# A change to a kernel

A Trainium2 kernel in raw Bass. Each change is traced through the code before it is run; then its result is given, and at the end why.

## The inputs

From the reference program:

~~~python
kernel_name = 'mk_gnn_preln_d1_gnn_r8_e1dc40'
_drawn_inputs = setup_inputs
def setup_inputs(seed: int=0):
    np.random.seed(seed)
    _w = jnp.asarray
    def _rec_inputs():
        import jax
        import jax.numpy as jnp
        _gk = jax.random.key(seed)
        x = -0.000202 + 1 * jax.random.normal(jax.random.fold_in(_gk, 1), (12500, 128), jnp.float32)
        src = jax.random.randint(jax.random.fold_in(_gk, 2), (200000,), 0, 12500, jnp.int32)
        dst = jax.random.randint(jax.random.fold_in(_gk, 3), (200000,), 0, 12500, jnp.int32)
        _o = jnp.argsort(dst, stable=True)
        src = src[_o]
        dst = dst[_o]
        edge_attr_128 = -8.16379e-05 + 0.999858 * jax.random.normal(jax.random.fold_in(_gk, 12), (200000, 128), jnp.float32)
        edge_weight = jax.random.uniform(jax.random.fold_in(_gk, 13), (200000,), jnp.float32, 0.0, 0.999998)
        return (x, src, dst, edge_attr_128, edge_weight)
    x, src, dst, edge_attr_128, edge_weight = _rec_inputs()
    def _L0_gnn_setup():
        import jax, jax.numpy as jnp
        import numpy as np
        N_NODES = 6250
        N_EDGES = 100000
        D = 128
        EPS = 1e-12
        key = jax.random.key(seed)
        ks = jax.random.split(key, 12)
        s = 1.0 / np.sqrt(D)
        return {'node_features': jax.random.normal(ks[0], (N_NODES, D), jnp.float32), 'edge_features': jax.random.normal(ks[1], (N_EDGES, D), jnp.float32), 'src': jax.random.randint(ks[2], (N_EDGES,), 0, N_NODES, jnp.int32), 'dst': jax.random.randint(ks[3], (N_EDGES,), 0, N_NODES, jnp.int32), 'edge_weight_raw': jax.random.uniform(ks[4], (N_EDGES,), jnp.float32), 'W_pool': jax.random.normal(ks[5], (D, D), jnp.float32) * s, 'b_pool': jnp.zeros((D,), jnp.float32), 'W1_self': jax.random.normal(ks[6], (D, D), jnp.float32) * s, 'W1_neigh': jax.random.normal(ks[7], (D, D), jnp.float32) * s, 'b1': jnp.zeros((D,), jnp.float32), 'W2_self': jax.random.normal(ks[8], (D, D), jnp.float32) * s, 'W2_neigh': jax.random.normal(ks[9], (D, D), jnp.float32) * s, 'b2': jnp.zeros((D,), jnp.float32)}
    _L0_gnn_all = _L0_gnn_setup()
    _L0_gnn_in = {k: v for k, v in _L0_gnn_all.items() if k in ('W_pool', 'b_pool', 'W1_self', 'W1_neigh', 'b1', 'W2_self', 'W2_neigh', 'b2')}
    del _L0_gnn_all
    return {'x': x, 'src': src, 'dst': dst, 'edge_attr_128': edge_attr_128, 'edge_weight': edge_weight, 'L0_gnn_W_pool': _L0_gnn_in['W_pool'], 'L0_gnn_b_pool': _L0_gnn_in['b_pool'], 'L0_gnn_W1_self': _L0_gnn_in['W1_self'], 'L0_gnn_W1_neigh': _L0_gnn_in['W1_neigh'], 'L0_gnn_b1': _L0_gnn_in['b1'], 'L0_gnn_W2_self': _L0_gnn_in['W2_self'], 'L0_gnn_W2_neigh': _L0_gnn_in['W2_neigh'], 'L0_gnn_b2': _L0_gnn_in['b2']}
def setup_inputs(seed=0):
    import zlib
    import numpy as np
    out = dict(_drawn_inputs(seed))
    spreads = {'L0_gnn_b_pool': (0.0, 0.8), 'L0_gnn_b1': (0.0, 0.8), 'L0_gnn_b2': (0.0, 0.1)}
    factors = {'edge_weight': 8.0, 'L0_gnn_W_pool': 8.0, 'L0_gnn_W1_neigh': 8.0, 'L0_gnn_W2_neigh': 8.0}
    for name, (base, spread) in spreads.items():
        noise = np.random.default_rng([zlib.crc32(name.encode()), seed]).standard_normal(out[name].shape)
        drawn = base * np.exp(spread * noise) if base else spread * noise
        out[name] = jnp.asarray(drawn.astype(out[name].dtype))
    for name, factor in factors.items():
        out[name] = (out[name] * factor).astype(out[name].dtype)
    return out
~~~

## The kernel

This version passes the check below. Parts that the changes do not touch are left out, as marked.

~~~python
from contextlib import ExitStack
import concourse.bass as bass
from concourse import mybir
P = 128
D = 128
N = 12500
E = 200000
NT = 98
NP = NT * P
TS = 1563
EP = TS * P
T = 16
NB = (TS + T - 1) // T
# ... lines 14 to 19 stand in the diff
K = 88
LOADS = [1, 1, 2, 4, 5, 6, 6]
# ... lines 22 to 31 stand in the diff
ACT = mybir.ActivationFunctionType
F32 = mybir.dt.float32
BF16 = mybir.dt.bfloat16
I32 = mybir.dt.int32
def tiles_of(g):
    if g >= NGR:
        return range(NGR * GT + (g - NGR) * GT, NGR * GT + (g - NGR + 1) * GT)
    return range(g * GT, min(g * GT + GT, NT))
def steps_of(b):
    return range(b * T, min(b * T + T, TS))
def hist_of(b):
    return [k for k in (2 * (b - H0), 2 * (b - H0) + 1) if 0 <= k < NB]
def build(nc, x, src, dstx, ew, w_pool, b_pool, w1s, w1n, b1, w2s, w2n, b2, out):
    feat = nc.dram_tensor("feat_tab", (NP, D), F32).ap()
    htab = nc.dram_tensor("h_tab", (NP, D), F32).ap()
    scan1 = nc.dram_tensor("scan1", (EP, RW), F32).ap()
    scan2 = nc.dram_tensor("scan2", (EP, D), F32).ap()
    with ExitStack() as ctx:
        def sb(name, shape, dt=F32):
            return ctx.enter_context(nc.sbuf_tensor(name, shape, dt))
        def ps(name, shape, dt=F32):
            return ctx.enter_context(nc.psum_tensor(name, shape, dt))
        def sem(name):
            return ctx.enter_context(nc.semaphore(name))
        A = sb("A", [P, NT, D])
        G = sb("G", [P, NG, D])
        S = sb("S", [P, NS, T, RW])
        TMP = S[:, NS - 1, :, :].rearrange("p t d -> p (t d)")[:, 0:TS]
        SRC = sb("SRC", [P, TS], I32)
        nh, nl = T * NT, T * P
        CP = sb("CP", [P, nh + nl])
        CUR = CP[:, 0:TS].bitcast(I32)
        PRV = CP[:, nh:nh + TS].bitcast(I32)
        HI = CP[:, 0:nh].bitcast(BF16).rearrange("p (k t n) -> p k t n", k=2, t=T)
        LO = CP[:, nh:nh + nl].bitcast(BF16).rearrange("p (k t n) -> p k t n", k=2, t=T)
        EW = sb("EW", [P, TS])
        M = sb("M", [P, TS])
        C = sb("C", [P, TS])
        WS = sb("WS", [P, TS])
        HB = sb("HB", [P, TS], BF16)
        LB = sb("LB", [P, TS], BF16)
        U = sb("U", [P, K * D])
        XR = U[:, :].rearrange("p (k d) -> p k d", d=D)
        at = [0]
        def part(*shape):
            n = 1
            for k in shape:
                n *= k
            at[0] += n
            assert at[0] <= K * D
            v = U[:, at[0] - n:at[0]]
            return v.rearrange("p (a b c) -> p a b c", b=shape[1], c=shape[2])
        NR = part(NRS, GT, RW)
        NTT = part(2, GT, P)
        RST = part(3, GT, D)
        X = part(3, GT, D)
        BB = sb("BB", [P, D])
        F = sb("F", [P, 3, GT, D])
        FR = sb("FR", [P, RW])
        CX = sb("CX", [P, P + 1])
        W = sb("W", [P, 5, D])
        BR = sb("BR", [1, 2, D])
        ident = sb("ident", [P, P])
# ... lines 95 to 101 stand in the diff
        cnt = sb("cnt", [P, 1])
        q = sb("q", [P, 1], I32)
        ac = sb("ac", [P, 1])
        eqf = sb("eqf", [P, 1])
        dg = sb("dg", [P, 2, P])
        abc = sb("abc", [P, P])
        cbc = sb("cbc", [P, P])
        cwx = sb("cwx", [P, P + 1])
# ... lines 110 to 115 stand in the diff
        rstd = sb("rstd", [P, NGX * GT])
        nmr = sb("nmr", [P, NGX * GT])
        deg = sb("deg", [P, NT])
        tot = sb("tot", [P, NT])
        inc = sb("inc", [P, NT])
        ef = sb("ef", [P, NT])
        eidx = sb("eidx", [P, NT], I32)
        has = sb("has", [P, NT])
        rdeg = sb("rdeg", [P, NT])
        sc1 = sb("sc1", [P, NT])
        sc2 = sb("sc2", [P, NT])
        ss = sb("ss", [P, NT])
        nr = sb("nr", [P, NT])
        rn = sb("rn", [P, NT])
        pT = [ps(f"pT{i}", [P, GT, P]) for i in range(2)]
        pM = [ps(f"pM{i}", [P, GT, D]) for i in range(2)]
        pH = ps("pH", [P, 512])
        pR = [ps(f"pR{i}", [P, 512]) for i in range(2)]
        pC = ps("pC", [P, 512])
        s_w = sem("s_w")
        s_b = sem("s_b")
        s_bb = sem("s_bb")
        s_srcx = sem("s_srcx")
        s_src = sem("s_src")
        s_dst = sem("s_dst")
        s_ew = sem("s_ew")
        s_cst = sem("s_cst")
        s_x = [sem(f"s_x{i}") for i in range(len(LOADS))]
        s_add = sem("s_add")
        s_var = sem("s_var")
        s_sq = sem("s_sq")
        s_st = sem("s_st")
        s_norm = sem("s_norm")
        s_tp = sem("s_tp")
        s_h0 = sem("s_h0")
        s_pm = sem("s_pm")
        s_feat = sem("s_feat")
        s_fst = [sem(f"s_fst{i}") for i in range(3)]
        s_v = sem("s_v")
        s_dg = sem("s_dg")
# ... lines 156 to 164 stand in the diff
        s_hc = sem("s_hc")
        s_cum = sem("s_cum")
        s_e = sem("s_e")
        s_rp = sem("s_rp")
        s_rc = sem("s_rc")
        s_lt = sem("s_lt")
        s_cx = sem("s_cx")
        s_cp = sem("s_cp")
        s_fg = sem("s_fg")
        s_ff = sem("s_ff")
        s_fs = sem("s_fs")
        s_n = [sem(f"s_n{i}") for i in range(NRS * GT)]
        s_sc = sem("s_sc")
        s_mt = sem("s_mt")
        s_nt = sem("s_nt")
        s_mm = sem("s_mm")
        s_rst = sem("s_rst")
        s_ssq = sem("s_ssq")
        s_nsq = sem("s_nsq")
        s_rn = sem("s_rn")
        s_hn = sem("s_hn")
        s_hst = [sem(f"s_hst{i}") for i in range(3)]
        s_qt = sem("s_qt")
        s_qh = sem("s_qh")
        s_qp = sem("s_qp")
        s_qc = sem("s_qc")
        s_x2 = [sem(f"s_xx{i}") for i in range(3)]
        s_y = sem("s_y")
        s_ost = [sem(f"s_ost{i}") for i in range(3)]
        def rows(tab, g):
            n = len(tiles_of(g))
            return tab[g * GT * P:(g * GT + n) * P, :].rearrange("(j p) d -> p j d", p=P)
        def uses(slot, n, of):
            return len(range(slot, of, n))
        def all_done(eng, sems, of, times=1):
            for i, s in enumerate(sems):
                eng.wait_ge(s, 16 * uses(i, len(sems), of) * times)
# ... lines 202 to 207 stand in the diff
            return A[:, g * GT:g * GT + len(tiles_of(g)), :]
        def turned(g):
            return F[:, g % 3, :, :] if g >= NGR else raw(g)
        def projected(g):
            return raw(g) if g >= NGR else F[:, g % 3, 0:len(tiles_of(g)), :]
# ... lines 213 to 219 stand in the diff
        @block.sync
        def _(sp):
            def load_x(g):
                sp.dma_start(X[:, g % 3, 0:len(tiles_of(g)), :], rows(x, g)).then_inc(s_x2[g % 3], 16)
            sp.dma_start(SRC[:, 0:K], src[:, 0:K]).then_inc(s_srcx, 16)
            g = 0
            for i, n in enumerate(LOADS):
                a, c = g * GT, min((g + n) * GT, NT)
                sp.dma_start(A[:, a:c, :], x[a * P:c * P, :].rearrange("(j p) d -> p j d", p=P)).then_inc(s_x[i], 16)
                g += n
                if i == 1:
                    sp.dma_start(W[:, 0, :], w_pool).then_inc(s_w, 16)
                    sp.dma_start(BB[:, :], b_pool.rearrange("(a d) -> a d", a=1).to_broadcast([P, D])).then_inc(s_bb, 16)
                if i == 3:
                    sp.dma_start(SRC[:, K:TS], src[:, K:TS]).then_inc(s_src, 16)
                    sp.dma_start(CUR[:, :], dstx[1:EP + 1].rearrange("(p t) -> p t", p=P)).then_inc(s_dst, 16)
                    sp.dma_start(PRV[:, :], dstx[0:EP].rearrange("(p t) -> p t", p=P)).then_inc(s_dst, 16)
                    sp.dma_start(EW[:, :], ew.rearrange("(p t) -> p t", p=P)).then_inc(s_ew, 16)
            for i, b in enumerate((b1, b2)):
                sp.dma_start(BR[:, i, :], b.rearrange("(a d) -> a d", a=1)).then_inc(s_b, 16)
            for i, w in enumerate((w1s, w1n, w2s, w2n)):
                sp.dma_start(W[:, i + 1, :], w).then_inc(s_b, 16)
            for g in range(NGR):
                sp.wait_ge(s_feat, g + 1)
                sp.dma_start(rows(feat, g), F[:, g % 3, 0:len(tiles_of(g)), :]).then_inc(s_fst[g % 3], 16)
            def store_blocks(phase):
                w = RW if phase == 0 else D
                tab = (scan1 if phase == 0 else scan2).rearrange("(p t) d -> p t d", p=P)
                for b in range(NB):
                    r = steps_of(b)
                    sp.wait_ge(s_cmb, phase * TS + r[-1] + 1)
                    if phase == 0:
                        sp.wait_ge(s_wc, b + 1)
                    sp.dma_start(tab[:, r[0]:r[-1] + 1, :], S[:, b % NS, 0:len(r), 0:w])\
                        .then_inc(s_sst[b % NS], 16)
            store_blocks(0)
            for g in range(NGR):
                sp.wait_ge(s_hn, g + 1)
                sp.dma_start(rows(htab, g), A[:, g * GT:g * GT + len(tiles_of(g)), :])\
# ... lines 259 to 262 left out
            for g in range(NGR):
                sp.wait_ge(s_y, g + 1)
                sp.dma_start(rows(out, g), F[:, g % 3, 0:len(tiles_of(g)), :]).then_inc(s_ost[g % 3], 16)
                if g + 3 < NGR:
                    load_x(g + 3)
            all_done(sp, s_ost, NGR)
        @block.gpsimd
        def _(pool):
            pool.memset(ident[:, :], 0.0).then_inc(s_cst, 1)
            pool.memset(ones[:, :], 1.0).then_inc(s_cst, 1)
            pool.memset(upper[:, :], 1.0).then_inc(s_cst, 1)
            pool.iota(iot[:, :], pattern=[[1, P]], base=0, channel_multiplier=0).then_inc(s_cst, 1)
            pool.iota(qi[:, :], pattern=[[0, 1]], base=-1, channel_multiplier=TS).then_inc(s_cst, 1)
            pool.wait_ge(s_cst, 5)
            pool.affine_select(out=ident[:, :], in_=ident[:, :], compare_op=ALU.not_equal, fill=1.0,
                               base=0, pattern=[[1, P]], channel_multiplier=-1).then_inc(s_cst, 1)
            pool.affine_select(out=upper[:, :], in_=upper[:, :], compare_op=ALU.is_ge, fill=0.0,
                               base=0, pattern=[[1, P]], channel_multiplier=-1).then_inc(s_cst, 1)
            def gather(dst, table, idx, s):
                pool.indirect_dma_start(out=dst, out_offset=None, in_=table,
                                        in_offset=bass.IndirectOffsetOnAxis(ap=idx, axis=0)).then_inc(s, 16)
# ... lines 284 to 296 stand in the diff
                tab = (scan1, scan2)[phase]
                w = (RW, D)[phase]
                all_done(pool, s_sst, NB, phase + 1)
                if phase == 0:
                    pool.wait_ge(s_q, 1)
                gather(FR[:, 0:w], tab, q[:, 0:1], s_fg)
                pool.wait_ge(s_ff, phase + 1)
                pool.indirect_dma_start(out=tab, out_offset=bass.IndirectOffsetOnAxis(ap=q[:, 0:1], axis=0),
                                        in_=FR[:, 0:w], in_offset=None).then_inc(s_fs, 16)
                pool.wait_ge(s_fs, 16 * (phase + 1))
            def node_rows(phase):
                tab = (scan1, scan2)[phase]
                w = (RW, D)[phase]
                if phase == 0:
                    pool.wait_ge(s_e, 1)
                for j in range(NT):
# ... lines 313 to 324 stand in the diff
            fix_runs(0)
            node_rows(0)
            all_done(pool, s_hst, NGR)
            edge_phase(1)
            fix_runs(1)
            node_rows(1)
        @block.scalar
        def _(act):
            def deviation(g):
                r = tiles_of(g)
                act.wait_ge(s_var, g + 1)
                act.activation(sd[:, r[0]:r[-1] + 1], mv[:, r[0]:r[-1] + 1, 1], ACT.Sqrt,
                               bias=eps5[:, 0:1]).then_inc(s_sq, 1)
            def normalise(g):
                act.wait_ge(s_st, g + 1)
                for j in tiles_of(g):
                    v = raw(g)[:, j % GT, :]
                    ins = act.activation(v, v, ACT.Relu, scale=rstd[:, j:j + 1], bias=nmr[:, j:j + 1])
                ins.then_inc(s_norm, 1)
            def rectify(g):
                act.wait_ge(s_add, g + 1)
                act.activation(projected(g), projected(g), ACT.Relu).then_inc(s_feat, 1)
            act.wait_ge(s_v, 1)
            for i in range(NGR + 3):
                if i < NGR:
                    deviation(i)
                if 0 <= i - 1 < NGR:
# ... lines 352 to 370 stand in the diff
                    deviation(NGR + b)
                if 0 <= b - 1 < NGX - NGR:
# ... lines 373 to 395 stand in the diff
                act.wait_ge(s_qt, b + 1)
                act.activation(NTT[:, 0, b % 2, :], pR[0][:, 0:P], ACT.Copy).then_inc(s_qh, 1)
                if b == 0:
                    all_done(act, s_hst, NGR)
                act.wait_ge(s_qp, b + 1)
                act.activation(A[:, b, :], pR[1][:, 0:D], ACT.Copy).then_inc(s_qc, 1)
        @block.vector
        def _(dve):
            chain = [0]
            def link(ins):
# ... lines 406 to 411 stand in the diff
                for j in tiles_of(g):
                    ins = dve.bn_stats(st6[:, g % 2, j % GT, :], raw(g)[:, j % GT, :])
                link(ins)
                for j in tiles_of(g):
                    ins = dve.bn_aggr(mv[:, j, :], st6[:, g % 2, j % GT, :])
                ins.then_inc(s_var, 1)
            def scales(g):
                r = tiles_of(g)
                c = slice(r[0], r[-1] + 1)
                dve.wait_ge(s_sq, g + 1)
                link(dve.reciprocal(rstd[:, c], sd[:, c]))
                dve.scalar_tensor_tensor(out=nmr[:, c], in0=mv[:, c, 0], scalar=-1.0, in1=rstd[:, c],
                                         op0=ALU.mult, op1=ALU.mult).then_inc(s_st, 1)
            def turn(g):
                dve.wait_ge(s_tp, g + 1)
                if g == NGR:
# ... lines 428 to 440 stand in the diff
                if i < NGR:
                    stats(i)
                if 0 <= i - 1 < NGR:
                    scales(i - 1)
                if 0 <= i - 2 < NGR:
                    turn(i - 2)
                if 0 <= i - 3 < NGR:
# ... lines 448 to 457 stand in the diff
                dve.tensor_tensor(eqf[:, :], TMP[:, 0:1], TMP[:, TS - 1:TS], ALU.is_equal)
                link(dve.tensor_scalar(WS[:, :], TMP[:, :], TMP[:, 0:1], None, ALU.is_equal, ALU.add,
                                       accum_out=cnt[:, :]))
# ... lines 461 to 492 stand in the diff
                dve.wait_ge(s_cmb, phase * TS + t)
                prev = S[:, (t - 1) // T % NS, (t - 1) % T, 0:D]
                if phase == 0:
                    ins = dve.scalar_tensor_tensor(out=o, in0=prev, scalar=C[:, t:t + 1], in1=g,
                                                   op0=ALU.add, op1=ALU.max)
                else:
                    ins = dve.scalar_tensor_tensor(out=o, in0=prev, scalar=M[:, t:t + 1], in1=g,
                                                   op0=ALU.mult, op1=ALU.add)
                ins.then_inc(s_cmb, 1)
            def one_hots(k):
                r = steps_of(k)
                n = len(r)
                if k >= 2:
# ... lines 506 to 514 stand in the diff
                dve.tensor_copy(deg[:, :], pH[:, 0:NT]).then_inc(s_hc, 1)
                dve.wait_ge(s_hc, 1)
                dve.tensor_scalar(has[:, :], deg[:, :], 1.0, None, ALU.min)
# ... lines 518 to 524 stand in the diff
                link(dve.tensor_tensor(inc[:, :], ef[:, :], pC[:, 256:256 + NT], ALU.add))
                dve.tensor_scalar(eidx[:, :], inc[:, :], 0.0, None, ALU.max).then_inc(s_e, 1)
            def carry(phase):
                w = (abc, cbc)[phase == 0]
                dve.wait_ge(s_lt, phase + 1)
                dve.tensor_tensor_scan(CX[:, 1:P + 1], w[:, :], pC[:, 0:P], 0.0,
                                       (ALU.mult, ALU.add)[phase == 0],
                                       (ALU.add, ALU.max)[phase == 0]).then_inc(s_cx, 1)
                dve.wait_ge(s_cp, phase + 1)
                link(dve.tensor_scalar(scr[:, :], pC[:, P:2 * P], (M, C)[phase == 0][:, 0:1], None,
                                       (ALU.mult, ALU.add)[phase == 0]))
                dve.wait_ge(s_fg, 16 * (phase + 1))
                dve.tensor_tensor(FR[:, 0:D], FR[:, 0:D], scr[:, :],
                                  (ALU.add, ALU.max)[phase == 0]).then_inc(s_ff, 1)
            for b in range(NB):
                for t in steps_of(b):
# ... lines 541 to 548 stand in the diff
                    run_ends()
                if b < NGX - NGR:
                    stats(NGR + b)
                if 0 <= b - 1 < NGX - NGR:
                    scales(NGR + b - 1)
                if 0 <= b - 2 < NGX - NGR:
                    turn(NGR + b - 2)
                if 0 <= b - 3 < NGX - NGR:
# ... lines 557 to 628 stand in the diff
                ins = pe.matmul(o, lhs, W[:, w, :], start=True, stop=b is None)
                if b is not None:
                    ins = pe.matmul(o, ones[0:1, :], BR[:, b, :], start=False, stop=True)
                return ins
# ... lines 633 to 648 stand in the diff
            for i in range(NGR + 1):
                if i < NGR:
                    turn(i)
                if i >= 1:
                    pool_features(i - 1)
            pe.wait_ge(s_b, 96)
            def histogram(k):
                pe.wait_ge(s_oh, k + 1)
                r = steps_of(k)
                for i, t in enumerate(r):
                    ins = pe.matmul(pH[:, 0:NT], LO[:, k % 2, i, :], HI[:, k % 2, i, :],
                                    start=(t == 0), stop=(t == TS - 1))
                ins.then_inc(s_hist, 1)
            for b in range(NB):
                if b >= 2:
                    pe.wait_ge(s_rc, b - 1)
                project(pR[b % 2][:, 0:D], A[:, b, :], 1, 0).then_inc(s_rp, 1)
                if b == 1:
                    pe.wait_ge(s_dg, 1)
                    pe.matmul(pC[:, 0:P], ones[:, :], dg[:, 0, :], start=True, stop=True)
                    pe.matmul(pC[:, P:2 * P], ones[:, :], dg[:, 1, :], start=True, stop=True).then_inc(s_bc, 1)
                if 0 <= b - 2 < NGX - NGR:
                    turn(NGR + b - 2)
                if 0 <= b - 3 < NGX - NGR:
                    pool_features(NGR + b - 3)
                for k in hist_of(b):
                    histogram(k)
# ... lines 676 to 682 stand in the diff
                last = TS - 1
                pe.transpose(pC[:, 0:P], S[:, last // T % NS, last % T, 0:D], ident[:, :]).then_inc(s_lt, 1)
# ... lines 685 to 709 stand in the diff
            for b in range(NB):
                pe.wait_ge(s_cmb, TS + steps_of(b)[0])
                if b >= 1:
                    pe.wait_ge(s_qh, b)
                pe.transpose(pR[0][:, 0:P], A[:, b, :], ident[:, :]).then_inc(s_qt, 1)
                pe.wait_ge(s_qh, b + 1)
                if b >= 1:
                    pe.wait_ge(s_qc, b)
                project(pR[1][:, 0:D], NTT[:, 0, b % 2, :], 3, 1).then_inc(s_qp, 1)
            carry(1)
            node_stage(1, s_y)
_NAMES = ["x", "src", "dstx", "ew", "w_pool", "b_pool", "w1s", "w1n", "b1", "w2s", "w2n", "b2"]
def kernel(x, src, dst, edge_attr_128, edge_weight, L0_gnn_W_pool, L0_gnn_b_pool, L0_gnn_W1_self,
           L0_gnn_W1_neigh, L0_gnn_b1, L0_gnn_W2_self, L0_gnn_W2_neigh, L0_gnn_b2):
    import numpy as np
    import concourse.bacc as bacc
    from concourse.bass_utils import run_bass_kernel_spmd
    def filled(a, before, n, value):
        a = np.asarray(a)
        o = np.full((n,) + a.shape[1:], value, a.dtype)
# ... lines 730 to 733 left out
    order = sorted(range(TS), key=column)
    srcs = filled(src, 0, EP, 0).reshape(P, TS)[:, order]
# ... lines 736 to 744 left out
    out = nc.dram_tensor("out_0", (NP, D), F32, kind="ExternalOutput").ap()
# ... lines 746 to 748 left out
~~~

## The check

Each version is built for the chip and then run in the instruction-level simulator with its race detector on. The run must end, and the outputs must be finite and agree with the reference within bounds. A version can fail by a data race, a semaphore race, a deadlock, NaN or inf, wrong values, a read of memory that it has not written, or a refusal by the build. The simulator fills memory that was never written with NaN and refuses most reads of bytes that still belong to an earlier tile.

## Change 1, to the kernel above

~~~diff
--- before.py
+++ after.py
@@ -14,6 +14,7 @@
 GT = 4
 NGR = (NT + GT - 1) // GT
 NG = 16
+NX = 32
 NS = 3
 RW = D + 1
 NRS = 3
@@ -22,10 +23,12 @@
 NGX = NGR + K // GT
 XAT = {320 + 8 * i: i for i in range(K)}
 SEQ = [t for t in range(TS) if t not in XAT]
-AT = {t: K + n for n, t in enumerate(SEQ)}
+AT = {t: n for n, t in enumerate(SEQ)}
 H0 = 30
+def slot_of(phase, t):
+    return len(SEQ) + t if phase else AT.get(t)
 def column(t):
-    return XAT[t] if t in XAT else AT[t]
+    return XAT[t] if t in XAT else K + AT[t]
 NEG = -1.0e38
 TINY = 1e-12
 ALU = mybir.AluOpType
@@ -95,7 +98,6 @@
         upper = sb("upper", [P, P])
         ones = sb("ones", [P, P])
         iot = sb("iot", [P, P], I32)
-        iob = sb("iob", [P, P], BF16)
         qi = sb("qi", [P, 1], I32)
         qb = sb("qb", [P, 1])
         qf = sb("qf", [P, 1])
@@ -110,6 +112,7 @@
         cw1 = sb("cw1", [P, 1])
         scr = sb("scr", [P, P])
         eps5 = sb("eps5", [P, 1])
+        neg = sb("neg", [P, 1])
         st6 = sb("st6", [P, 2, GT, 6])
         mv = sb("mv", [P, NGX * GT, 2])
         sd = sb("sd", [P, NGX * GT])
@@ -156,9 +159,14 @@
         s_bc = sem("s_bc")
         s_q = sem("s_q")
         s_g = [sem(f"s_g{i}") for i in range(NG)]
+        s_xg = [sem(f"s_xg{i}") for i in range(NX)]
         s_mul = sem("s_mul")
         s_cmb = sem("s_cmb")
         s_wc = sem("s_wc")
+        s_ws = sem("s_ws")
+        s_hl = sem("s_hl")
+        s_m = sem("s_m")
+        s_c = sem("s_c")
         s_sst = [sem(f"s_sst{i}") for i in range(NS)]
         s_oh = sem("s_oh")
         s_hist = sem("s_hist")
@@ -202,6 +210,11 @@
         def arrived(eng, sems, i, of=0):
             n = len(sems)
             eng.wait_ge(sems[i % n], 16 * (uses(i % n, n, of) + i // n + 1))
+        iota_ps = pC[:, 384:512]
+        def bank(g):
+            return g % 2 if g < NGR else 0
+        def scaled(t):
+            return (pT, pM)[t // 4 % 2][1][:, t % 4, :]
         def raw(g):
             if g >= NGR:
                 return XR[:, (g - NGR) * GT:(g - NGR + 1) * GT, :]
@@ -213,7 +226,7 @@
         def raw_arrived(eng, g):
             if g >= NGR:
                 for i in range((g - NGR) * GT, (g - NGR + 1) * GT):
-                    arrived(eng, s_g, i)
+                    arrived(eng, s_xg, i)
             else:
                 eng.wait_ge(s_x[max(i for i in range(len(LOADS)) if sum(LOADS[:i]) <= g)], 16)
         block = ctx.enter_context(nc.Block())
@@ -284,13 +297,11 @@
             def edge_phase(phase):
                 table = (feat, htab)[phase]
                 for t in range(TS) if phase else SEQ:
-                    n = TS + t if phase else AT[t]
+                    n = slot_of(phase, t)
                     if phase:
-                        pool.wait_ge(s_cmb, TS + t - NG + 1)
-                    elif n - NG >= K:
-                        pool.wait_ge(s_cmb, SEQ[n - NG - K] + 1)
-                    else:
-                        pool.wait_ge(s_g[n % NG], 16 * (n // NG))
+                        pool.wait_ge(s_mul, (TS + t - NG if t >= NG else SEQ[t - NG]) + 1)
+                    elif n >= NG:
+                        pool.wait_ge(s_mul, SEQ[n - NG] + 1)
                     c = column(t)
                     gather(G[:, n % NG, :], table, SRC[:, c:c + 1], s_g[n % NG])
             def fix_runs(phase):
@@ -313,12 +324,14 @@
                     g = j // GT
                     if j % GT == 0 and g >= NRS:
                         pool.wait_ge(s_mt, phase * NGR + g - NRS + 1)
+                        if phase == 0:
+                            pool.wait_ge(s_sc, g - NRS + 1)
                     gather(NR[:, g % NRS, j % GT, 0:w], tab, eidx[:, j:j + 1], s_n[j % (NRS * GT)])
             pool.wait_ge(s_srcx, 16)
             for t, i in XAT.items():
-                if i >= NG:
-                    pool.wait_ge(s_g[i % NG], 16 * (i // NG))
-                gather(XR[:, i, :], x, SRC[:, i:i + 1], s_g[i % NG])
+                if i >= NX:
+                    pool.wait_ge(s_xg[i % NX], 16 * (i // NX))
+                gather(XR[:, i, :], x, SRC[:, i:i + 1], s_xg[i % NX])
             pool.wait_ge(s_src, 16)
             all_done(pool, s_fst, NGR)
             edge_phase(0)
@@ -352,19 +365,34 @@
                     normalise(i - 1)
                 if 0 <= i - 3 < NGR:
                     rectify(i - 3)
+                if i == 13:
+                    act.wait_ge(s_m, 1)
+                    act.activation(C[:, :], M[:, :], ACT.Identity, scale=-NEG, bias=neg[:, 0:1]).then_inc(s_c, 1)
             def multiply(phase, t):
-                n = TS + t if phase else AT.get(t)
+                n = slot_of(phase, t)
                 if n is None:
                     act.wait_ge(s_feat, NGR + XAT[t] // GT + 1)
                     v = XR[:, XAT[t], :]
                 else:
                     arrived(act, s_g, n)
                     v = G[:, n % NG, :]
-                act.activation(v, v, ACT.Copy, scale=EW[:, t:t + 1]).then_inc(s_mul, 1)
+                if t % 4 == 0 and (phase or t >= 8):
+                    act.wait_ge(s_cmb, phase * TS + max(t - 4, 0))
+                act.activation(scaled(t), v, ACT.Copy, scale=EW[:, t:t + 1]).then_inc(s_mul, 1)
             act.wait_ge(s_ew, 16)
+            act.wait_ge(s_h0, NGR)
             for b in range(NB):
-                for t in steps_of(b):
+                r = steps_of(b)
+                for t in r:
                     multiply(0, t)
+                if b == 0:
+                    act.wait_ge(s_ws, 1)
+                if b >= NS:
+                    arrived(act, s_sst, b - NS)
+                act.activation(S[:, b % NS, 0:len(r), D], WS[:, r[0]:r[-1] + 1], ACT.Copy).then_inc(s_wc, 1)
+                if b == 1:
+                    act.activation(HB[:, :], PRV, ACT.Copy)
+                    act.activation(LB[:, :], CUR, ACT.Copy).then_inc(s_hl, 1)
                 act.wait_ge(s_rp, b + 1)
                 act.activation(A[:, b, :], pR[b % 2][:, 0:D], ACT.Copy).then_inc(s_rc, 1)
                 if b < NGX - NGR:
@@ -373,23 +401,21 @@
                     normalise(NGR + b - 1)
                 if 0 <= b - 3 < NGX - NGR:
                     rectify(NGR + b - 3)
-            for i in range(NGR + 1):
-                if i < NGR:
-                    r = tiles_of(i)
-                    act.wait_ge(s_rst, i + 1)
-                    for j in r:
-                        ins = act.activation(F[:, i % 3, j % GT, :], RST[:, i % 3, j % GT, :], ACT.Square,
-                                             accum_out=ss[:, j:j + 1])
-                    ins.then_inc(s_ssq, 1)
-                    act.wait_ge(s_ssq, i + 1)
-                    act.activation(nr[:, r[0]:r[-1] + 1], ss[:, r[0]:r[-1] + 1], ACT.Sqrt).then_inc(s_nsq, 1)
-                g = i - 1
-                if g >= 0:
-                    act.wait_ge(s_rn, g + 1)
-                    for j in tiles_of(g):
-                        ins = act.activation(A[:, j, :], RST[:, g % 3, j % GT, :], ACT.Relu,
-                                             scale=rn[:, j:j + 1])
-                    ins.then_inc(s_hn, 1)
+            for g in range(NGR):
+                r = tiles_of(g)
+                act.wait_ge(s_rst, g + 1)
+                for j in r:
+                    ins = act.activation(F[:, g % 3, j % GT, :], RST[:, g % 3, j % GT, :], ACT.Square,
+                                         accum_out=ss[:, j:j + 1])
+                ins.then_inc(s_ssq, 1)
+                act.wait_ge(s_ssq, g + 1)
+                act.activation(nr[:, r[0]:r[-1] + 1], ss[:, r[0]:r[-1] + 1], ACT.Sqrt).then_inc(s_nsq, 1)
+                act.wait_ge(s_rn, g + 1)
+                for j in r:
+                    ins = act.activation(A[:, j, :], RST[:, g % 3, j % GT, :], ACT.Relu,
+                                         scale=rn[:, j:j + 1])
+                ins.then_inc(s_hn, 1)
+            act.wait_ge(s_nt, NGR)
             for b in range(NB):
                 for t in steps_of(b):
                     multiply(1, t)
@@ -406,6 +432,7 @@
                 chain[0] += 1
                 ins.then_inc(s_v, 1)
                 dve.wait_ge(s_v, chain[0])
+            dve.memset(neg[:, :], NEG)
             link(dve.memset(eps5[:, :], 1e-5))
             def stats(g):
                 raw_arrived(dve, g)
@@ -428,13 +455,13 @@
                     all_done(dve, s_fst, NGR)
                 if g >= NGR + 3:
                     dve.wait_ge(s_pm, g - 2)
-                dve.tensor_copy(turned(g), pT[g % 2][:, 0:len(tiles_of(g)), :]).then_inc(s_h0, 1)
+                dve.tensor_copy(turned(g), pT[bank(g)][:, 0:len(tiles_of(g)), :]).then_inc(s_h0, 1)
             def add_bias(g):
                 dve.wait_ge(s_pm, g + 1)
                 if 3 <= g < NGR:
                     arrived(dve, s_fst, g - 3)
                 n = len(tiles_of(g))
-                dve.tensor_tensor(projected(g), pM[g % 2][:, 0:n, :],
+                dve.tensor_tensor(projected(g), pM[bank(g)][:, 0:n, :],
                                   BB[:, :].unsqueeze(1).to_broadcast([P, n, D]), ALU.add).then_inc(s_add, 1)
             dve.wait_ge(s_bb, 16)
             for i in range(NGR + 3):
@@ -448,10 +475,10 @@
                     add_bias(i - 3)
                 if i == 12:
                     dve.wait_ge(s_dst, 32)
-                    link(dve.tensor_tensor(M[:, :], CUR[:, :], PRV[:, :], ALU.is_equal))
-                    link(dve.tensor_scalar(C[:, :], M[:, :], -NEG, NEG, ALU.mult, ALU.add))
+                    dve.tensor_tensor(M[:, :], CUR[:, :], PRV[:, :], ALU.is_equal).then_inc(s_m, 1)
             dve.wait_ge(s_ew, 16)
             dve.wait_ge(s_cst, 7)
+            dve.wait_ge(s_c, 1)
             def prelude():
                 dve.tensor_copy(TMP[:, :], CUR[:, :])
                 link(dve.tensor_copy(qb[:, :], qi[:, :]))
@@ -461,32 +488,31 @@
                 link(dve.tensor_tensor(ac[:, :], eqf[:, :], M[:, 0:1], ALU.mult))
                 dve.tensor_tensor(q[:, :], qb[:, :], cnt[:, :], ALU.add).then_inc(s_q, 1)
                 link(dve.tensor_tensor_scan(TMP[:, :], M[:, :], EW[:, :], 0.0, ALU.mult, ALU.add))
+                dve.tensor_copy(iota_ps, iot[:, :])
                 dve.tensor_scalar(dg[:, 0, :], ident[:, :], ac[:, 0:1], None, ALU.mult)
                 dve.tensor_scalar(dg[:, 1, :], ident[:, :], TMP[:, TS - 1:TS], None, ALU.mult).then_inc(s_dg, 1)
                 dve.memset(CX[:, 0:1], 0.0)
                 dve.memset(cwx[:, 0:1], 0.0)
                 dve.tensor_scalar(PRV[:, :], CUR[:, :], 7, None, ALU.logical_shift_right)
-                link(dve.tensor_copy(iob[:, :], iot[:, :]))
-                dve.tensor_copy(HB[:, :], PRV[:, :])
                 dve.wait_ge(s_bc, 1)
                 link(dve.tensor_copy(abc[:, :], pC[:, 0:P]))
                 link(dve.tensor_scalar(cbc[:, :], abc[:, :], -NEG, NEG, ALU.mult, ALU.add))
                 link(dve.tensor_tensor_scan(cwx[:, 1:P + 1], abc[:, :], pC[:, P:2 * P], 0.0, ALU.mult, ALU.add))
                 link(dve.tensor_tensor(scr[:, :], cwx[:, 0:P], ident[:, :], ALU.mult))
                 link(dve.tensor_reduce(cw1[:, :], scr[:, :], mybir.AxisListType.X, ALU.add))
-                link(dve.tensor_tensor_scan(WS[:, :], M[:, :], EW[:, :], cw1[:, 0:1], ALU.mult, ALU.add))
-                link(dve.tensor_scalar(CUR[:, :], CUR[:, :], 127, None, ALU.bitwise_and))
-                link(dve.tensor_copy(LB[:, :], CUR[:, :]))
+                dve.tensor_scalar(CUR[:, :], CUR[:, :], 127, None, ALU.bitwise_and)
+                dve.tensor_tensor_scan(WS[:, :], M[:, :], EW[:, :], cw1[:, 0:1], ALU.mult,
+                                       ALU.add).then_inc(s_ws, 1)
             def combine(phase, t):
                 b, i = t // T, t % T
-                n = TS + t if phase else AT.get(t)
-                g = XR[:, XAT[t], :] if n is None else G[:, n % NG, :]
+                g = scaled(t)
                 o = S[:, b % NS, i, 0:D]
                 if i == 0 and b >= NS:
                     arrived(dve, s_sst, b - NS, phase * NB)
                 elif i == 0 and phase:
                     dve.wait_ge(s_sst[b], 16 * uses(b, NS, NB))
-                dve.wait_ge(s_mul, phase * TS + t + 1)
+                if t % 4 == 0:
+                    dve.wait_ge(s_mul, phase * TS + min(t + 4, TS))
                 if t == 0:
                     dve.tensor_copy(o, g).then_inc(s_cmb, 1)
                     return
@@ -506,9 +532,9 @@
                     dve.wait_ge(s_hist, k - 1)
                 c = slice(r[0], r[-1] + 1)
                 dve.tensor_tensor(HI[:, k % 2, 0:n, :], HB[:, c].unsqueeze(2).to_broadcast([P, n, NT]),
-                                  iob[:, 0:NT].unsqueeze(1).to_broadcast([P, n, NT]), ALU.is_equal)
+                                  iota_ps[:, 0:NT].unsqueeze(1).to_broadcast([P, n, NT]), ALU.is_equal)
                 dve.tensor_tensor(LO[:, k % 2, 0:n, :], LB[:, c].unsqueeze(2).to_broadcast([P, n, P]),
-                                  iob[:, :].unsqueeze(1).to_broadcast([P, n, P]),
+                                  iota_ps.unsqueeze(1).to_broadcast([P, n, P]),
                                   ALU.is_equal).then_inc(s_oh, 1)
             def run_ends():
                 dve.wait_ge(s_hist, NB)
@@ -518,7 +544,7 @@
                 link(dve.tensor_scalar(ef[:, :], deg[:, :], 1.0, None, ALU.max))
                 link(dve.reciprocal(rdeg[:, :], ef[:, :]))
                 dve.wait_ge(s_cum, 1)
-                link(dve.tensor_copy(tot[:, :], pC[:, 384:384 + NT]))
+                link(dve.tensor_copy(tot[:, :], pC[:, 0:NT]))
                 link(dve.tensor_tensor_scan(inc[:, :], ones[:, 0:NT], tot[:, :], 0.0, ALU.mult, ALU.add))
                 link(dve.scalar_tensor_tensor(out=ef[:, :], in0=inc[:, :], scalar=-1.0, in1=tot[:, :],
                                               op0=ALU.add, op1=ALU.subtract))
@@ -541,8 +567,8 @@
                     combine(0, t)
                 if b == 0:
                     prelude()
-                r = steps_of(b)
-                dve.tensor_copy(S[:, b % NS, 0:len(r), D], WS[:, r[0]:r[-1] + 1]).then_inc(s_wc, 1)
+                if b == H0 - 1:
+                    dve.wait_ge(s_hl, 1)
                 for k in hist_of(b):
                     one_hots(k)
                 if b == H0 + NB // 2 + 1:
@@ -557,72 +583,58 @@
                     add_bias(NGR + b - 3)
             carry(0)
             dve.wait_ge(s_rc, NB)
-            def scale_rows(phase, g):
+            def node_scales(g):
                 r = tiles_of(g)
                 c = slice(r[0], r[-1] + 1)
-                n = len(r)
                 for j in r:
-                    arrived(dve, s_n, j, phase * NT)
-                if phase == 0:
-                    link(dve.tensor_scalar(sc2[:, c], NR[:, g % NRS, 0:n, D], TINY, None, ALU.max))
-                    link(dve.reciprocal(sc1[:, c], sc2[:, c]))
-                    link(dve.tensor_tensor(sc1[:, c], sc1[:, c], has[:, c], ALU.mult))
-                    dve.tensor_tensor(sc2[:, c], sc1[:, c], rdeg[:, c], ALU.mult)
-                sc = (sc1, sc2)[phase]
-                for j in r:
-                    ins = dve.tensor_scalar(NR[:, g % NRS, j % GT, 0:D], NR[:, g % NRS, j % GT, 0:D],
-                                            sc[:, j:j + 1], None, ALU.mult)
-                ins.then_inc(s_sc, 1)
+                    arrived(dve, s_n, j)
+                link(dve.tensor_scalar(sc2[:, c], NR[:, g % NRS, 0:len(r), D], TINY, None, ALU.max))
+                link(dve.reciprocal(sc1[:, c], sc2[:, c]))
+                link(dve.tensor_tensor(sc1[:, c], sc1[:, c], has[:, c], ALU.mult))
+                dve.tensor_tensor(sc2[:, c], sc1[:, c], rdeg[:, c], ALU.mult).then_inc(s_sc, 1)
             def copy_rows(phase, g):
                 n = len(tiles_of(g))
-                k = phase * NGR + g
-                dve.wait_ge(s_mt, k + 1)
-                if g >= 2:
-                    dve.wait_ge(s_mm, k - 1)
+                dve.wait_ge(s_mt, phase * NGR + g + 1)
                 dve.tensor_copy(NTT[:, g % 2, 0:n, :], pT[g % 2][:, 0:n, :]).then_inc(s_nt, 1)
-            for i in range(NGR + 3):
-                if i < NGR:
-                    scale_rows(0, i)
-                g = i - 1
-                if 0 <= g < NGR:
-                    copy_rows(0, g)
-                g = i - 2
-                if 0 <= g < NGR:
-                    n = len(tiles_of(g))
-                    dve.wait_ge(s_mm, g + 1)
+            def add_scaled(phase, g, to):
+                dve.wait_ge(s_mm, phase * NGR + g + 1)
+                for j in tiles_of(g):
+                    ins = dve.scalar_tensor_tensor(out=to[:, j % GT, :], in0=pM[g % 2][:, j % GT, :],
+                                                   scalar=(sc1, sc2)[phase][:, j:j + 1], in1=A[:, j, :],
+                                                   op0=ALU.mult, op1=ALU.add)
+                return ins
+            for i in range(NGR + 1):
+                if i >= 1:
+                    g = i - 1
                     if g >= 3:
                         dve.wait_ge(s_hn, g - 2)
-                    dve.tensor_tensor(RST[:, g % 3, 0:n, :], pM[g % 2][:, 0:n, :],
-                                      A[:, g * GT:g * GT + n, :], ALU.add).then_inc(s_rst, 1)
-                g = i - 3
-                if 0 <= g < NGR:
-                    r = tiles_of(g)
+                    add_scaled(0, g, RST[:, g % 3, :, :]).then_inc(s_rst, 1)
+                if i < NGR:
+                    node_scales(i)
+                    copy_rows(0, i)
+                if i >= 1:
+                    r = tiles_of(i - 1)
                     c = slice(r[0], r[-1] + 1)
-                    dve.wait_ge(s_nsq, g + 1)
+                    dve.wait_ge(s_nsq, i)
                     link(dve.tensor_scalar(nr[:, c], nr[:, c], TINY, None, ALU.max))
                     dve.reciprocal(rn[:, c], nr[:, c]).then_inc(s_rn, 1)
             for t in range(TS):
                 combine(1, t)
             carry(1)
             dve.wait_ge(s_qc, NB)
-            for i in range(NGR + 2):
-                if i < NGR:
-                    scale_rows(1, i)
-                g = i - 1
-                if 0 <= g < NGR:
-                    copy_rows(1, g)
-                g = i - 2
-                if 0 <= g < NGR:
+            for i in range(NGR + 1):
+                if i >= 1:
+                    g = i - 1
                     n = len(tiles_of(g))
-                    dve.wait_ge(s_mm, NGR + g + 1)
-                    link(dve.tensor_tensor(RST[:, g % 3, 0:n, :], pM[g % 2][:, 0:n, :],
-                                           A[:, g * GT:g * GT + n, :], ALU.add))
+                    link(add_scaled(1, g, pM[g % 2]))
                     arrived(dve, s_x2, g)
                     if g >= 3:
                         arrived(dve, s_ost, g - 3)
-                    dve.scalar_tensor_tensor(out=F[:, g % 3, 0:n, :], in0=RST[:, g % 3, 0:n, :], scalar=0.0,
+                    dve.scalar_tensor_tensor(out=F[:, g % 3, 0:n, :], in0=pM[g % 2][:, 0:n, :], scalar=0.0,
                                              in1=X[:, g % 3, 0:n, :], op0=ALU.max,
                                              op1=ALU.add).then_inc(s_y, 1)
+                if i < NGR:
+                    copy_rows(1, i)
         @block.tensor
         def _(pe):
             def project(o, lhs, w, b):
@@ -633,16 +645,16 @@
             def turn(g):
                 pe.wait_ge(s_norm, g + 1)
                 if g >= 2:
-                    pe.wait_ge(s_h0, g - 1)
+                    pe.wait_ge(s_h0, g - 1 if g < NGR else g)
                 for j in tiles_of(g):
-                    ins = pe.transpose(pT[g % 2][:, j % GT, :], raw(g)[:, j % GT, :], ident[:, :])
+                    ins = pe.transpose(pT[bank(g)][:, j % GT, :], raw(g)[:, j % GT, :], ident[:, :])
                 ins.then_inc(s_tp, 1)
             def pool_features(g):
                 pe.wait_ge(s_h0, g + 1)
                 if g >= 2:
-                    pe.wait_ge(s_add, g - 1)
+                    pe.wait_ge(s_add, g - 1 if g < NGR else g)
                 for j in tiles_of(g):
-                    ins = project(pM[g % 2][:, j % GT, :], turned(g)[:, j % GT, :], 0, None)
+                    ins = project(pM[bank(g)][:, j % GT, :], turned(g)[:, j % GT, :], 0, None)
                 ins.then_inc(s_pm, 1)
             pe.wait_ge(s_cst, 7)
             pe.wait_ge(s_w, 16)
@@ -676,7 +688,7 @@
                 if b == H0 + NB // 2 + 1:
                     pe.wait_ge(s_hc, 1)
                     pe.matmul(pC[:, 256:256 + NT], upper[:, :], deg[:, :], start=True, stop=True)
-                    pe.matmul(pC[:, 384:384 + NT], ones[:, :], deg[:, :], start=True,
+                    pe.matmul(pC[:, 0:NT], ones[:, :], deg[:, :], start=True,
                               stop=True).then_inc(s_cum, 1)
             def carry(phase):
                 pe.wait_ge(s_cmb, (phase + 1) * TS)
@@ -685,25 +697,18 @@
                 pe.wait_ge(s_cx, phase + 1)
                 pe.transpose(pC[:, P:2 * P], CX[:, 0:P], ident[:, :]).then_inc(s_cp, 1)
             def node_stage(phase, read):
-                for i in range(NGR + 1):
-                    if i < NGR:
-                        k = phase * NGR + i
-                        pe.wait_ge(s_sc, k + 1)
-                        if k >= 2:
-                            pe.wait_ge(s_nt, k - 1)
-                        for j in tiles_of(i):
-                            ins = pe.transpose(pT[i % 2][:, j % GT, :], NR[:, i % NRS, j % GT, 0:D],
-                                               ident[:, :])
-                        ins.then_inc(s_mt, 1)
-                    g = i - 1
-                    if g >= 0:
-                        pe.wait_ge(s_nt, phase * NGR + g + 1)
-                        if g >= 2:
-                            pe.wait_ge(read, g - 1)
-                        for j in tiles_of(g):
-                            ins = project(pM[g % 2][:, j % GT, :], NTT[:, g % 2, j % GT, :],
-                                          (2, 4)[phase], None)
-                        ins.then_inc(s_mm, 1)
+                for g in range(NGR):
+                    k = phase * NGR + g
+                    for j in tiles_of(g):
+                        arrived(pe, s_n, j, phase * NT)
+                        ins = pe.transpose(pT[g % 2][:, j % GT, :], NR[:, g % NRS, j % GT, 0:D], ident[:, :])
+                    ins.then_inc(s_mt, 1)
+                    pe.wait_ge(s_nt, k + 1)
+                    if g >= 2:
+                        pe.wait_ge(read, g - 1)
+                    for j in tiles_of(g):
+                        ins = project(pM[g % 2][:, j % GT, :], NTT[:, g % 2, j % GT, :], (2, 4)[phase], None)
+                    ins.then_inc(s_mm, 1)
             carry(0)
             node_stage(0, s_rst)
             pe.wait_ge(s_hn, NGR)
~~~

### Trace

1. Hunks in order.
- `NX = 32`; `AT` starts at 0; `slot_of` numbers phase 1 from `len(SEQ)` = 1563 − 88 = 1475.
- `iob` dropped; `neg`, `s_xg`, `s_ws`, `s_hl`, `s_m`, `s_c` added.
- `iota_ps = pC[:, 384:512]`; `bank(g)` is 0 for g ≥ NGR = 25; `scaled(t)` alternates `pT[1]` and `pM[1]` every four steps.
- Pool: `G` reuse waits on `s_mul`; `XR` gathers use `s_xg`; `node_rows` adds `s_sc`.
- ScalarE: computes `C`, writes `scaled(t)`, copies `WS`, `HB`, `LB`; node loop unskewed; waits on `s_h0`, `s_nt`.
- VectorE: `M` signals `s_m`; prelude writes `iota_ps`; `combine` reads `scaled`; `one_hots` reads `iota_ps`; `tot` from `pC[:, 0:NT]`; `node_scales`, `add_scaled`.
- TensorE: `bank(g)`, total matmul into `pC[:, 0:NT]`, unskewed `node_stage`.

2. Space and operands. PSUM: 2 + 2 + 1 + 2 + 1 = 8 banks, unchanged, each tile 2 KiB. SBUF loses 256 bytes and gains 4. All PSUM writes are fp32. `combine`, `one_hots` and `add_scaled` each have one PSUM input, as the Trainium skill, "PSUM — Partial Sum Buffer", requires. Semaphores grow by 36: 16 + 32 + 12 + 7 + 15 in lists plus about 50 single ones, roughly 135 of the 256 on the core, of which some are reserved. No printed operand is illegal.

3. `G` slots. Phase 0: n = 16 waits `s_mul ≥ SEQ[0] + 1` = 1, the multiply that read slot 0. `s_mul` counts every t in order, so `SEQ[n-NG] + 1` names the right reader, which itself waited `arrived(act, s_g, n)`. Phase 1, t = 0: n = 1475, slot 3; `SEQ[-16]` is `SEQ[1459]`, also slot 3. t = 16 waits 1563 + 1. `arrived` for n = 1475 asks 16 × (92 + 1), and slot 3 has had 93 gathers. The counts agree.

4. `XR` gathers. i = 32 waits `s_xg[0] ≥ 16`; `raw_arrived` for i = 87 waits `s_xg[23] ≥ 48` (i = 23, 55, 87). One DMA per semaphore is in flight.

5. `scaled` in steady state. ScalarE at t = 8 waits `s_cmb ≥ 4`: steps 0–3 have read `pT[1]`. VectorE at t = 0 waits `s_mul ≥ 4`; at t = 1560, `min(1564, 1563)`. ScalarE writes one bank while VectorE reads the other. Phase 1, t = 4 waits `s_cmb ≥ 1563`, already met.

6. First writes of `scaled` in phase 0: is `pM[1]` free at t = 4?
- `pT[1]`: last read by `turn(23)`; `act.wait_ge(s_h0, NGR)` covers it.
- `pM[1]`: last read by `add_bias(23)`, which gives `s_add` = 24. ScalarE's `rectify(24)` waits `s_add ≥ 25` before the block loop. That wait closes it.
- Extra groups use bank 0: `turn(25)` waits `s_h0 ≥ 25`, `pool_features(25)` waits `s_add ≥ 25`. Both name group 24, the previous bank-0 user.

7. Phase 1 first writes. `act.wait_ge(s_nt, NGR)` covers `pT`. `pM[1]` is read by `add_scaled(0, 23)`; ScalarE waited `s_rst ≥ 25` in its node loop. At the end, `node_stage(1)` follows `carry(1)`, whose `s_cmb ≥ 2·TS` covers all reads of `scaled`.

8. `C` and `neg`. `memset(neg)` has no increment, but the next memset increments `s_v`, and ScalarE waits `s_v ≥ 1`; the VectorE queue is FIFO, and a one-element memset precedes it. At i = 13 ScalarE waits `s_m`, raised at VectorE's i = 12, which needs only earlier `s_sq`, `s_tp`, `s_pm`. No cycle forms. C = 1e38·M − 1e38, as before; `dve.wait_ge(s_c, 1)` guards its use.

9. Prelude on VectorE. `PRV` is overwritten by the shift after `M` read it (`s_m` → `s_c`). `tensor_copy(iota_ps, iot)` precedes the `s_dg` increment, and TensorE's `pC` matmuls wait `s_dg`, so the bank is not shared in time. `start=True` clears bits, not data, so columns 384–511 survive. Removed links: the `iob` link ordered the shift, now ordered by `link` on `abc`. The mask `CUR & 127` follows the shift's read with five links between. `s_bc` needs `s_rc` only for b ≥ 2, so prelude waits on nothing that waits on `s_ws`.

10. `HB` and `LB` on ScalarE at b = 1. The mask has no increment, but the `WS` scan after it raises `s_ws`, waited at b = 0. `HI` and `LO` alias `CUR` and `PRV`; `s_hl` at b = 29 precedes `one_hots(0)` at b = 30. `s_hl` rides on the `LB` copy, behind the `HB` copy on the same FIFO.

11. The `WS` copy into `S[:, b % NS, :, D]`. `TMP` aliases slot 2, columns 0–1562. Is it still read? Last read is `dg[:, 1, :]`, before `s_ws`; slot 2 is first written at b = 2. For b = 3, `arrived(act, s_sst, 0)` waits 16 on `s_sst[0]`. Store b waits `s_wc ≥ b + 1`; store b + 3 cannot issue before ScalarE's wait passed. VectorE writes columns 0:D, disjoint bytes.

12. `pC` bank during histograms. `one_hots` runs b = 30…78 (k = 96, 97 at b = 78). TensorE writes `pC` at b = 30 + 49 + 1 = 80 after `s_hc`, which follows `s_hist ≥ 98`, which follows `s_oh`. Both matmuls land before `s_cum`; columns 256–353 keep their data after the second `start=True`. Earlier reads of `pC[:, 0:P]` were in prelude. `carry(0)` follows `s_cmb ≥ TS`, after `run_ends`. No overlap.

13. Node stage without `s_nt ≥ k − 1` and `s_mm` waits.
- `pT[g % 2]` at g = 2: TensorE waited `s_nt ≥ 2` at g = 1, covering copy 0.
- `NTT[:, 0]` at i = 2: `add_scaled(0, 1)` waited `s_mm ≥ 2` just before, covering projection 0.
- `pT[0]` at g = 0: last extra `turn(46)` was waited through `s_h0` in `pool_features(46)`; `pM[0]`'s last `add_bias` at b = 24 precedes `s_cmb ≥ TS`.
- `NR` reuse: g = 3 waits `s_mt ≥ 1` and `s_sc ≥ 1`, covering both readers.
- `sc1` read: `link` inside `node_scales`; `sc2` is read only in phase 1.
- Cycle? VectorE i = 1: `s_rst` 1, `node_scales(1)`, `copy_rows(1)` needs `s_mt ≥ 2`, available after `s_nt ≥ 1`; then `s_nsq ≥ 1` needs only `s_rst ≥ 1`. It advances.
- Phase 1: in-place `pM` is linked, then read; `s_y ≥ g − 1` frees it.

14. Values. Scaling moves after the projection; a per-node scale commutes with the row-wise product, and j is the partition after projection. For nodes with `has` = 0 the gathered row is a written, finite scan row, so 0 × finite = 0. `sc1` peaks at 1e12, finite.

15. `XR` aliases `NR`, `NTT`, `RST`. Last `XR` read is multiply t = 1016 (block 63); VectorE's combine waits `s_mul` past it before `s_e` at b = 80, and Pool waits `s_e`. `load_x` start lines are left out.

16. Weighing. No step led to a failure. The riskiest new access is ScalarE's write of `scaled(4)` into `pM[1]` with no `s_cmb` wait, closed by `act.wait_ge(s_add, g + 1)` in `rectify(24)`. Next come reads ordered only by a later instruction's increment (steps 8 and 10), a possible race report. The forecast is a pass.

Verdict before the run: it passes the check (chance of passing: 66 in 100).

### Result

The version passed the check.

## Why change 1 passed

A near version failed with a data race:

~~~text
PsumBankConflict: PSUM bank conflict (core 0): PE WRITE(pC) and the earlier DVE WRITE(pC) both use PSUM bank 7, partitions 0-31, and nothing orders them: the earlier instruction is DVE instruction #328 and engine PE is only synchronized with DVE instructions through #324.
Prior Instruction I-22968 : DVE TensorCopy out=[dt.float32@pC_set+384:[[512, 128], [1, 128]]] in=[dt.int32@iot_set:[[128, 128], [1, 128]]]  update:S[s_v]++1
[cut]
~~~

From that version to this one:

~~~diff
--- before.py
+++ after.py
@@ -489,4 +489,5 @@
                 dve.tensor_tensor(q[:, :], qb[:, :], cnt[:, :], ALU.add).then_inc(s_q, 1)
                 link(dve.tensor_tensor_scan(TMP[:, :], M[:, :], EW[:, :], 0.0, ALU.mult, ALU.add))
+                dve.tensor_copy(iota_ps, iot[:, :])
                 dve.tensor_scalar(dg[:, 0, :], ident[:, :], ac[:, 0:1], None, ALU.mult)
                 dve.tensor_scalar(dg[:, 1, :], ident[:, :], TMP[:, TS - 1:TS], None, ALU.mult).then_inc(s_dg, 1)
@@ -494,5 +495,4 @@
                 dve.memset(cwx[:, 0:1], 0.0)
                 dve.tensor_scalar(PRV[:, :], CUR[:, :], 7, None, ALU.logical_shift_right)
-                link(dve.tensor_copy(iota_ps, iot[:, :]))
                 dve.wait_ge(s_bc, 1)
                 link(dve.tensor_copy(abc[:, :], pC[:, 0:P]))
~~~

The most exposed place is the new `iota_ps = pC[:, 384:512]`. VectorE now writes into the bank where TensorE writes `pC[:, 0:P]` and `pC[:, P:2 * P]` at `b == 1`. The Trainium skill, "PSUM — Partial Sum Buffer", states the deciding rule: two engines on one bank × quadrant at once collide even on disjoint columns. The message applies the same rule.

Here `dve.tensor_copy(iota_ps, iot[:, :])` stands before the `dg[:, 1, :]` instruction that carries `.then_inc(s_dg, 1)`, and `pe.wait_ge(s_dg, 1)` precedes both matmuls. The copy has no increment of its own; it is covered through VectorE's FIFO queue, an order the checker accepted.

The near version issued `link(dve.tensor_copy(iota_ps, iot[:, :]))` after that increment and before `dve.wait_ge(s_bc, 1)`. `link` raises `s_v`, on which the printed TensorE code does not wait. The message names that copy (`pC_set+384`, from `iot_set`) as DVE instruction #328, with PE synchronized only through #324. The gap of four fits the diff: two memsets, the shift, then the copy. The PE write is cut from the message; it is likely one of the two `dg` matmuls. In the original kernel that position held a copy into `iob`, an SBUF tile, so no PSUM bank was involved.

On a chip. No chip run of this version is shown, and a pass in the simulator leaves that open.

The trace in hindsight. Step 9 decided it: the copy "precedes the `s_dg` increment", and TensorE waits on `s_dg`. Step 16 ranked `pM[1]` riskiest, while the near version broke at `iota_ps`.

Step 2's semaphore count holds as an estimate: `s_fst`, `s_sst`, `s_hst`, `s_x2`, `s_ost` give 15 and `s_g`, `s_xg`, `s_n`, `s_x` give 67, so the lists hold 82; the single ones are 55, which makes 137 of the 256 on the core, of which some are reserved.

The pass settles, for the checker only, the doubt over `neg`, `HB` and the `CUR` mask, ordered by a later instruction's increment. Step 15 rested on left-out `load_x` lines.

Three statements of the trace are false without changing the verdict. Step 14 says "j is the partition after projection": `j` numbers the tile, and the node within the tile is the partition, which is why `sc1[:, j:j+1]` works as a per-partition scalar. Step 13 says `sc2` "is read only in phase 1": `dve.reciprocal(sc1[:, c], sc2[:, c])` reads it in phase 0, after a `link`. Step 8 says VectorE's i = 12 "needs only earlier `s_sq`, `s_tp`, `s_pm`": it also waits on `s_dst`, on `s_x` and on earlier `s_fst`, none of which needs `s_c`.

To carry over. When a change places a constant in spare columns of a PSUM bank that TensorE also writes, check against each TensorE write there that the VectorE write carries or comes before an increment, on a VectorE compute instruction or a drain, that TensorE waits on ahead of that write, or that it comes after a wait on the increment of that TensorE write or a later matmul. Disjoint columns and a same-engine `link` do not order the two engines.
